# A change to a kernel

A Trainium2 kernel in Tile for eight cores. Each change is traced through the code before it is run; then its result is given, and at the end why.

## The inputs

From the reference program:

~~~python
kernel_name = 'mk_adj_ffn_d2_adj_r2_697c00'
~~~

The reference program's inputs, by name, type and shape, before any split over the cores:

~~~text
x: bfloat16 [2048, 256]
adj: bfloat16 [2048, 2048]
L0_ffn_gate_w: bfloat16 [64, 256]
L0_ffn_w1: bfloat16 [64, 256, 128]
L0_ffn_w3: bfloat16 [64, 256, 128]
L0_ffn_w2: bfloat16 [64, 128, 256]
L0_ffn_sw1: bfloat16 [256, 256]
L0_ffn_sw3: bfloat16 [256, 256]
L0_ffn_sw2: bfloat16 [256, 256]
L1_gnn_W_sa: bfloat16 [256, 256]
L1_gnn_a_sa: bfloat16 [1, 512]
L1_gnn_W_gcnb: bfloat16 [256, 256]
L1_gnn_b_gcnb: bfloat16 [256]
L1_gnn_Wa: bfloat16 [1, 512]
L1_gnn_ba: bfloat16 [1]
L1_gnn_Wb: bfloat16 [1, 512]
L1_gnn_bb: bfloat16 [1]
L1_ffn_Wg: bfloat16 [256, 8]
L1_ffn_W1: bfloat16 [8, 256, 256]
L1_ffn_b1: bfloat16 [8, 256]
L1_ffn_W2: bfloat16 [8, 256, 256]
L1_ffn_b2: bfloat16 [8, 256]
L1_ffn_gamma: bfloat16 [8, 256]
L1_ffn_beta: bfloat16 [8, 256]
~~~

## The kernel

This version passes the check below. Parts that the changes do not touch are left out, as marked.

~~~python
import numpy as np
import concourse.bass as bass
import concourse.tile as tile
from concourse import mybir
from concourse.libnrt import PhysicalAddress
from concourse.replica_groups import get_dma_mask_from_physical, logical_to_physical_core_id
BF = mybir.dt.bfloat16
F32 = mybir.dt.float32
FH = mybir.dt.float16
I32 = mybir.dt.int32
ALU = mybir.AluOpType
ACTF = mybir.ActivationFunctionType
AX = mybir.AxisListType.X
G = [list(range(8))]
CORES = ("core_a", "core_b", "hbm")
C = 24
CHUNKS = (0, 16), (16, 8)
CAP = 512
SYNC = mybir.DependencyInfo(mybir.DependencyClass.Sync, mybir.DependencyReason.DATA)
def input_shard_spec():
    return {"x": (CORES, None), "adj": (CORES, None)}
def kernel(tc, ins, outs):
    nc = tc.nc
    out = outs[0]
    V, S, T, P, SY = nc.vector, nc.scalar, nc.tensor, nc.gpsimd, nc.sync
# ... lines 26 to 31 left out
    ):
        def bank(dtype=F32):
            return ps.tile([128, 512] if dtype == F32 else [128, 1024], dtype, name="bank")
        ev1 = [sb.tile([128, 8, 258], FH, name=f"ev1{t}") for t in range(2)]
        cnta = sb.tile([128, 8, 64], BF, name="cnta")
        xr = [sb.tile([128, 8, 2, 8, n], FH, name=f"xr{l0}") for l0, n in CHUNKS]
        yr = [sb.tile([128, 6, 256], BF, name=f"yr{h}") for h in range(2)]
        ev3f = [sb.tile([128, 8, 130], F32, name=f"ev3_{t}") for t in range(2)]
        ev4 = [sb.tile([128, 8, 256], BF, name=f"ev4_{t}") for t in range(2)]
        x0 = sb.tile([128, 2, 256], BF, name="x0")
        adjn = sb.tile([128, 2, 2048], BF, name="adjn")
        adr = ins["adj"][:, :].rearrange("(t p) j -> p t j", p=128)
        SY.dma_start(out=x0[:], in_=ins["x"][:, :].rearrange("(t p) d -> p t d", p=128))
        gw = wp.tile([64, 256], BF, name="gw")
# ... lines 46 to 56 left out
        def gather(i, dst, src):
            inc = cc.remote_dma_broadcast_einops(dst, src, remote_sem=cc.sems[i], repeat="R p f -> S p R f")
            cc.wait_inc(cc.sems[i], inc, acquire=[dst])
        def alltoall(i, dst, src, pattern):
            inc = cc.remote_dma_broadcast_einops(dst, src, remote_sem=cc.sems[i], rearrange=pattern)
            cc.wait_inc(cc.sems[i], inc, acquire=[dst])
        iotaW = wp.tile([128, 512], BF, name="iotaW")
# ... lines 64 to 67 left out
        ones = wp.tile([128, 128], BF, name="ones")
        V.memset(ones[:], 1.0)
        nhalf = wp.tile([128, 16], F32, name="nhalf")
        V.memset(nhalf[:], -0.5)
        mine1 = [sb.tile([128, 258], FH, name=f"mine1{t}") for t in range(2)]
        for tt in range(2):
            V.memset(mine1[tt][:, 256:258], 1.0)
        identf = wp.tile([128, 128], F32, name="identf")
        P.memset(identf[:], 0.0)
        P.affine_select(out=identf[:], in_=identf[:], pattern=[[-1, 128]], compare_op=ALU.not_equal, fill=1.0, base=0, channel_multiplier=1)
        ident = wp.tile([128, 128], BF, name="ident")
        V.tensor_copy(out=ident[:], in_=identf[:])
        identh = wp.tile([128, 128], FH, name="identh")
        V.tensor_copy(out=identh[:], in_=identf[:])
        warm = wp.tile([128, 4], F32, name="warm")
        S.activation(out=warm[:, 0:1], in_=nhalf[:, 0:1], func=ACTF.Silu)
        gsu = wp.tile([64, 1], F32, name="gsu")
        gwc = wp.tile([64, 256], FH, name="gwc")
        S.activation(out=gwc[:], in_=gw[:], func=ACTF.Identity, scale=1.0 / 256, accum_out=gsu[:])
        gwT = wp.tile([128, 2, 64], FH, name="gwT")
        def keep_warm(n):
            pt = bank()
            for _ in range(n):
                T.matmul(pt[:], lhsT=iotaW[:, 0:128], rhs=iotaW[:], start=True, stop=True)
        def stats(src, name):
            st = rot.tile([128, 6], F32, name="bnst")
            mv = sb.tile([128, 2], F32, name=name + "mv")
            ve = sb.tile([128, 1], F32, name=name + "ve")
            rstd = sb.tile([128, 1], F32, name=name + "rs")
            V.bn_stats(out=st[:], in_=src)
            V.bn_aggr(out=mv[:], in_=st[:])
            V.tensor_scalar(out=ve[:], in0=mv[:, 1:2], scalar1=1e-5, scalar2=None, op0=ALU.add)
            P.tensor_tensor(out=rstd[:], in0=ve[:], in1=nhalf[:, 0:1], op=ALU.pow)
            return mv, rstd
        def normalize(dst, src, ms):
            V.tensor_scalar(out=dst, in0=src, scalar1=ms[0][:, 0:1], scalar2=ms[1][:], op0=ALU.subtract, op1=ALU.mult)
        ms = [stats(x0[:, tt, :], f"l0{tt}") for tt in range(2)]
        for tt in range(2):
            normalize(mine1[tt][:, 0:256], x0[:, tt, :], ms[tt])
            gather([0, 9][tt], ev1[tt][:], mine1[tt][:])
        V.tensor_scalar(out=gwc[:], in0=gw[:], scalar1=gsu[:], scalar2=None, op0=ALU.subtract)
        sent1 = wp.tile([128, 1], F32, name="sent1")
        gate1 = P.memset(sent1[:], 0.0)
        geB = [sb.tile([128, 2, 128], BF, name=f"geB{i}") for i in range(4)]
        for i in range(4):
            P.memset(geB[i][:].rearrange("p i m -> p (i m)").bitcast(F32), 0.0)
        upper = wp.tile([128, 128], BF, name="upper")
        P.affine_select(out=upper[:], in_=ones[:], pattern=[[1, 128]], compare_op=ALU.is_gt, fill=0.0, base=0, channel_multiplier=-1)
        iotaC = wp.tile([128, C, 8], BF, name="iotaC")
        P.iota(iotaC[:], pattern=[[1, C], [0, 8]], base=1, channel_multiplier=0, allow_small_or_imprecise_dtypes=True)
        PwT = sb.tile([128, 12, 256], BF, name="PwT")
        first, gates = [], [gate1]
        def load(name, shape, view, t=None):
            t = wp.tile(shape, BF, name=name) if t is None else t
            d = SY.dma_start(out=t[:] if not isinstance(t, bass.AP) else t, in_=view)
            if not first or (gates and gates[0] is not gate1 and len(first) == 1):
                tc.add_manual_dep(d.ins, gates[0].ins.name, SYNC, reason="behind the exchange")
                first.append(d)
            return t
        kp = "(k p) n -> p k n"
        rows = wp.tile([24, 128], BF, name="rows")
# ... lines 129 to 134 left out
        prev = wp.tile([128, 8], F32, name="prev")
        SY.dma_start(out=prev[:], in_=tri[bass.ds(pid, 1), :].broadcast_to([128, 8]))
        fw2 = wp.tile([128, 8, 2, 256], BF, name="fw2")
# ... lines 138 to 140 left out
        sw3 = load("sw3", [128, 2, 256], ins["L0_ffn_sw3"][:, :].rearrange("(p k) n -> p k n", k=2))
        w1 = load("w1", [128, 8, 2, 128], ins["L0_ffn_w1"][bass.ds(pid * 8, 8), :, :].rearrange("e (p k) h -> p e k h", k=2))
        w3 = load("w3", [128, 8, 2, 128], ins["L0_ffn_w3"][bass.ds(pid * 8, 8), :, :].rearrange("e (p k) h -> p e k h", k=2))
        w2 = load("w2", [128, 8, 256], ins["L0_ffn_w2"][bass.ds(pid * 8, 8), :, :].rearrange("e p d -> p e d"))
        sw2 = load("sw2", [128, 2, 256], ins["L0_ffn_sw2"][:, :].rearrange(kp, p=128))
        wg = wp.tile([128, 2, 258], BF, name="wg")
        load("", None, ins["L1_gnn_W_gcnb"][:, :].rearrange(kp, p=128), wg[:, :, 0:256])
        brow = wp.tile([128, 258], BF, name="brow")
# ... lines 149 to 154 left out
        b2c = wp.tile([128, 256], BF, name="b2c")
        P.memset(b2c[:], 0.0)
        fbeta = load("fbeta", [8, 256], ins["L1_ffn_beta"][:, :])
        fw1 = sb.tile([128, 8, 2, 256], BF, name="fw1", tag="mN")
        prevb = wp.tile([128, 8], BF, name="prevb")
        P.tensor_copy(out=prevb[:], in_=prev[:])
        junk = [sb.tile([128, 2048], BF, name=f"junk{t}", tag=f"he{t}") for t in range(2)]
        cntq = sb.tile([128, 2, 4], F32, name="cntq")
        adjT = sb.tile([128, 16, 256], BF, name="adjT")
        maskN = sb.tile([128, 16, 256], BF, name="maskN")
        maskP = sb.tile([128, 16, 256], BF, name="maskP", tag="mN")
        for q in range(4):
            pt = bank(BF)
            for kk in range(4):
                for tt in range(2):
                    k = q * 4 + kk
                    T.transpose(pt[:, kk * 256 + tt * 128: kk * 256 + tt * 128 + 128], adjn[:, tt, k * 128:(k + 1) * 128], ident[:])
            S.copy(out=adjT[:, q * 4:(q + 1) * 4, :].rearrange("p k i -> p (k i)"), in_=pt[:])
            V.tensor_single_scalar(out=maskP[:, q * 4:(q + 1) * 4, :], in_=adjT[:, q * 4:(q + 1) * 4, :], scalar=0.0, op=ALU.is_gt)
            for tt in range(2):
                V.tensor_scalar(out=junk[0][:, 0:512], in0=adjn[:, tt, q * 512:(q + 1) * 512], scalar1=0.0, scalar2=0.0, op0=ALU.is_gt, op1=ALU.add, accum_out=cntq[:, tt, q:q + 1])
        cnt = sb.tile([128, 2], F32, name="cnt")
        asum = sb.tile([128, 2], F32, name="asum")
        rsq = sb.tile([128, 2], F32, name="rsq")
        rdeg = sb.tile([128, 2], F32, name="rdeg")
        arat = sb.tile([128, 2], F32, name="arat")
        S.activation(out=junk[1][:], in_=adjn[:, 0, :], func=ACTF.Identity, accum_out=asum[:, 0:1])
        asum2 = sb.tile([128, 1], F32, name="asum2")
        S.activation(out=junk[1][:, 0:1024], in_=adjn[:, 1, 1024:2048], func=ACTF.Identity, accum_out=asum2[:])
        V.tensor_reduce(out=cnt[:], in_=cntq[:], axis=AX, op=ALU.add)
        V.tensor_scalar(out=cnt[:], in0=cnt[:], scalar1=1e-24, scalar2=None, op0=ALU.max)
        P.tensor_tensor(out=rsq[:], in0=cnt[:], in1=nhalf[:, 0:2], op=ALU.pow)
        V.tensor_scalar(out=junk[0][:, 0:1024], in0=adjn[:, 1, 0:1024], scalar1=1.0, scalar2=0.0, op0=ALU.mult, op1=ALU.add, accum_out=asum[:, 1:2])
        V.tensor_tensor(out=asum[:, 1:2], in0=asum[:, 1:2], in1=asum2[:], op=ALU.add)
        V.tensor_tensor(out=rdeg[:], in0=cnt[:], in1=rsq[:], op=ALU.mult)
        V.tensor_tensor(out=rdeg[:], in0=rdeg[:], in1=asum[:], op=ALU.add)
        V.reciprocal(out=rdeg[:], in_=rdeg[:])
        V.tensor_tensor(out=arat[:], in0=rdeg[:], in1=rsq[:], op=ALU.mult)
        pa = [bank() for _ in range(2)]
        pm = [bank() for _ in range(2)]
        def mix(pb, w, t, tt):
            for r in range(8):
                T.matmul(pb[tt][:, 0:256], lhsT=w[:, 2 * r + t, tt * 128:(tt + 1) * 128], rhs=ev1[t][:, r, 0:256], start=(t == 0 and r == 0), stop=(t == 1 and r == 7))
# ... lines 198 to 200 left out
        S.copy(out=gwT[:].rearrange("p k e -> p (k e)"), in_=pt[:, 0:128])
        sel = wp.tile([128, 8, 128], BF, name="sel")
        S.copy(out=sel[:], in_=ident[:, 0:8].unsqueeze(2).broadcast_to([128, 8, 128]))
        ws = wp.tile([128, 8, 2], F32, name="ws")
        def mean_w2(e, ks=(0, 1)):
            for k in ks:
                jk = rot.tile([128, 256], BF, name="jk", bufs=1)
                S.activation(out=jk[:], in_=fw2[:, e, k, :], func=ACTF.Identity, scale=1.0 / 256, accum_out=ws[:, e, k:k + 1])
        def centre(e, eng=None, ks=(0, 1)):
            for k in ks:
                (eng or V).tensor_scalar(out=fw2[:, e, k, :], in0=fw2[:, e, k, :], scalar1=ws[:, e, k:k + 1], scalar2=1.0, op0=ALU.subtract, op1=ALU.mult)
        for e in range(2):
            mean_w2(e)
        vf = wp.tile([128, 2, 2], F32, name="vf")
        jvs = []
        for k in range(2):
            for j in range(2):
                jv = rot.tile([128, 256], F32, name="rf", bufs=4) if k == 0 else sb.tile([128, 256], F32, name=f"jv{j}", tag=f"x2h{j}")
                P.tensor_tensor(out=jv[:], in0=wsa[:, k, :], in1=abc[:, j * 256:(j + 1) * 256], op=ALU.mult)
                jvs.append((jv, k, j))
        for r in range(8):
            for tt in range(2):
                for pb, w in ((pm, maskP), (pa, adjT)):
                    T.matmul(pb[tt][:, 0:256], lhsT=w[:, 2 * r, tt * 128:(tt + 1) * 128], rhs=ev1[0][:, r, 0:256], start=(r == 0), stop=False)
        rT = wp.tile([128, 24], BF, name="rT")
        pt = bank(BF)
        T.transpose(pt[:, 0:24], rows[:], ident[0:24, 0:24])
        V.tensor_copy(out=rT[:], in_=pt[:, 0:24])
        for tt in range(2):
            mix(pm, maskP, 1, tt)
            if tt == 0:
                mix(pa, adjT, 1, 0)
        x1 = [sb.tile([128, 256], F32, name=f"x1{t}") for t in range(2)]
        x1h = [sb.tile([128, 256], FH, name=f"x1h{t}") for t in range(2)]
        xn1 = [sb.tile([128, 256], FH, name=f"xn1{t}") for t in range(2)]
        xR1 = sb.tile([128, 2, 256], FH, name="xR1")
        xT1 = sb.tile([128, 2, 256], FH, name="xT1")
        top = [sb.tile([128, 8], F32, name=f"top{t}") for t in range(2)]
        A = [sb.tile([128, 64], BF, name=f"A{t}") for t in range(2)]
        hrs = [sb.tile([128, 1], F32, name=f"hrs{t}") for t in range(2)]
        nmr = [sb.tile([128, 1], F32, name=f"nmr{t}") for t in range(2)]
        pl = [None, None]
        def lnT(src, dst, tt, xT, inter, eng=None):
            pt = bank(FH)
            for k in range(2):
                T.transpose(pt[:, k * 128:(k + 1) * 128], dst[:, (slice(k, 256, 2) if inter else slice(k * 128, (k + 1) * 128))], identh[:])
            (S.copy if eng is None else eng.tensor_copy)(out=xT[:, :, tt * 128:(tt + 1) * 128], in_=pt[:, 0:256].rearrange("p (k t) -> p k t", k=2))
        ms = [None, None]
        u1 = [rot.tile([128, 256], F32, name="rf", bufs=4) for _ in range(2)]
        posf = sb.tile([128, 2, 64], BF, name="posf")
        cntb = sb.tile([128, 64], BF, name="cntb")
        Pm = [sb.tile([128, 8 * C * 8], BF, name=f"Pm{t}") for t in range(2)]
        def chunk(tt, ch):
            l0, n = CHUNKS[ch]
            return Pm[tt][:, l0 * 64:(l0 + n) * 64].rearrange("p (s l e) -> p s l e", s=8, e=8)
        ngm = [sb.tile([128, 1], F32, name=f"ngm{t}") for t in range(2)]
        ve1 = [sb.tile([128, 1], F32, name=f"ve1{t}") for t in range(2)]
        mv1 = [sb.tile([128, 2], F32, name=f"mv1{t}") for t in range(2)]
        rs1 = [sb.tile([128, 1], F32, name=f"rs1{t}") for t in range(2)]
        st1 = [sb.tile([128, 6], F32, name=f"st1{t}") for t in range(2)]
        def rows1(tt):
            V.scalar_tensor_tensor(out=x1h[tt][:], in0=pa[tt][:, 0:256], scalar=rdeg[:, tt:tt + 1], in1=u1[tt][:], op0=ALU.mult, op1=ALU.add)
        def sum1(tt):
            V.scalar_tensor_tensor(out=u1[tt][:], in0=pm[tt][:, 0:256], scalar=arat[:, tt:tt + 1], in1=x0[:, tt, :], op0=ALU.mult, op1=ALU.add)
        def rstd1(tt):
            V.tensor_scalar(out=ve1[tt][:], in0=mv1[tt][:, 1:2], scalar1=1e-5, scalar2=None, op0=ALU.add)
            V.tensor_scalar(out=ngm[tt][:], in0=mv1[tt][:, 0:1], scalar1=-1.0, scalar2=None, op0=ALU.mult)
            P.tensor_tensor(out=rs1[tt][:], in0=ve1[tt][:], in1=nhalf[:, 0:1], op=ALU.pow)
            P.tensor_tensor(out=nmr[tt][:], in0=ngm[tt][:], in1=rs1[tt][:], op=ALU.mult)
            P.tensor_scalar(out=hrs[tt][:], in0=rs1[tt][:], scalar1=0.5, scalar2=1.0, op0=ALU.mult, op1=ALU.mult)
        def logits1(tt):
            pl[tt] = bank()
            for k in range(2):
                T.matmul(pl[tt][:, 0:64], lhsT=xR1[:, k, tt * 128:(tt + 1) * 128], rhs=gwT[:, k, :], start=(k == 0), stop=(k == 1))
        def top1(tt):
            V.max(out=top[tt][:], in_=pl[tt][:, 0:64])
        def pick1(tt):
            V.tensor_scalar(out=A[tt][:], in0=pl[tt][:, 0:64], scalar1=top[tt][:, 1:2], scalar2=None, op0=ALU.is_ge)
        def norm1(tt):
            S.activation(out=xn1[tt][:], in_=x1h[tt][:], func=ACTF.Identity, scale=rs1[tt][:], bias=nmr[tt][:])
        def onehot(ch, tt):
            l0, n = CHUNKS[ch]
            pv = posf[:, tt, :].rearrange("p (s e) -> p s e", e=8).unsqueeze(2).broadcast_to([128, 8, n, 8])
            V.tensor_tensor(out=chunk(tt, ch), in0=iotaC[:, l0:l0 + n, :].unsqueeze(1).broadcast_to([128, 8, n, 8]), in1=pv, op=ALU.is_equal)
        def position(pp, tt):
            V.scalar_tensor_tensor(out=posf[:, tt, :], in0=pp[:, 0:64], scalar=1.0, in1=A[tt][:], op0=ALU.add, op1=ALU.mult)
        sum1(0)
        V.tensor_single_scalar(out=maskN[:, 0:4, :], in_=adjT[:, 0:4, :], scalar=0.0, op=ALU.not_equal)
        rows1(0)
        V.tensor_single_scalar(out=maskN[:, 4:8, :], in_=adjT[:, 4:8, :], scalar=0.0, op=ALU.not_equal)
        lnT(None, x1h[0], 0, xR1, False)
        mean_w2(2)
        mean_w2(3, (0,))
        centre(0, P, (0,))
        mix(pa, adjT, 1, 1)
        sum1(1)
        V.bn_stats(out=st1[0][:], in_=x1h[0][:])
        logits1(0)
        keep_warm(2)
        V.bn_aggr(out=mv1[0][:], in_=st1[0][:])
        rstd1(0)
        rows1(1)
        lnT(None, x1h[1], 1, xR1, False)
        keep_warm(2)
        V.bn_stats(out=st1[1][:], in_=x1h[1][:])
        top1(0)
        V.bn_aggr(out=mv1[1][:], in_=st1[1][:])
# ... lines 308 to 311 left out
        pp0 = bank()
        T.matmul(pp0[:, 0:64], lhsT=upper[:], rhs=A[0][:], start=True, stop=True)
        keep_warm(2)
        top1(1)
        position(pp0, 0)
        pick1(1)
        onehot(0, 0)
        pp1 = bank()
        T.matmul(pp1[:, 0:64], lhsT=upper[:], rhs=A[1][:], start=True, stop=False)
        T.matmul(pp1[:, 0:64], lhsT=ones[:], rhs=A[0][:], start=False, stop=True)
        position(pp1, 1)
        onehot(0, 1)
        ppc = bank()
        T.matmul(ppc[:, 0:64], lhsT=ones[:], rhs=A[0][:], start=True, stop=False)
        T.matmul(ppc[:, 0:64], lhsT=ones[:], rhs=A[1][:], start=False, stop=True)
        keep_warm(2)
        norm1(1)
        S.copy(out=cntb[:], in_=ppc[:, 0:64])
        gather(1, cnta[:], cntb[:])
        sg = sb.tile([128, 2, 2], F32, name="sg")
        for tt in range(2):
            S.activation(out=sg[:, tt, :], in_=top[tt][:, 0:2], func=ACTF.Tanh, scale=hrs[tt][:])
        mean_w2(3, (1,))
        centre(0, P, (1,))
        centre(1, P, (0,))
        onehot(1, 0)
        onehot(1, 1)
        mxf = sb.tile([128, 1], F32, name="mxf")
        V.tensor_reduce(out=mxf[:], in_=cntb[:], axis=AX, op=ALU.max)
        mxi = sb.tile([128, 1], I32, name="mxi")
        V.tensor_copy(out=mxi[:], in_=mxf[:])
        ssum = sb.tile([128, 2], F32, name="ssum")
        wd = sb.tile([128, 2], F32, name="wd")
        Wr = sb.tile([128, 2, 64], F32, name="Wr")
        Wt = sb.tile([128, 2, 64], BF, name="Wt")
        gpos = sb.tile([128, 2, 64], F32, name="gpos")
        xg = [sb.tile([128, 8, 2, 8, n], FH, name=f"xg{l0}") for l0, n in CHUNKS]
        V.scalar_tensor_tensor(out=x1[0][:], in0=pa[0][:, 0:256], scalar=rdeg[:, 0:1], in1=u1[0][:], op0=ALU.mult, op1=ALU.add)
        for i, (ch, s0, sn, kd) in enumerate(((0, 0, 4, 0), (0, 0, 4, 1), (0, 4, 4, 0), (0, 4, 4, 1), (1, 0, 8, 0), (1, 0, 8, 1))):
            pg = bank()
# ... lines 352 to 358 left out
            if i == 1:
                b2s = wp.tile([8, 1], F32, name="b2s")
                S.activation(out=b2c[0:8, :], in_=fb2[:], func=ACTF.Identity, scale=1.0 / 256, accum_out=b2s[:])
            if i == 2:
                V.tensor_scalar(out=sg[:], in0=sg[:], scalar1=0.5, scalar2=0.5, op0=ALU.mult, op1=ALU.add)
                V.tensor_reduce(out=ssum[:], in_=sg[:], axis=AX, op=ALU.add)
                V.tensor_tensor(out=wd[:], in0=sg[:, :, 0], in1=sg[:, :, 1], op=ALU.subtract)
                V.scalar_tensor_tensor(out=x1[1][:], in0=pa[1][:, 0:256], scalar=rdeg[:, 1:2], in1=u1[1][:], op0=ALU.mult, op1=ALU.add)
        gates[0] = gate2 = P.memset(sent1[:], 0.0)
        load("", None, ins["L1_ffn_W1"][:, :, :].rearrange("e (k p) h -> p e k h", p=128), fw1[:])
        fgam = load("fgam", [128, 8, 256], ins["L1_ffn_gamma"][:, :].unsqueeze(0).broadcast_to([128, 8, 256]))
        V.tensor_scalar(out=ssum[:], in0=ssum[:], scalar1=1e-20, scalar2=0.4, op0=ALU.add, op1=ALU.mult)
        V.reciprocal(out=ssum[:], in_=ssum[:])
# ... lines 372 to 374 left out
        for tt in range(2):
            V.tensor_scalar(out=Wr[:, tt, :], in0=pl[tt][:, 0:64], scalar1=top[tt][:, 0:1], scalar2=wd[:, tt:tt + 1], op0=ALU.is_equal, op1=ALU.mult)
        for tt in range(2):
            V.scalar_tensor_tensor(out=Wr[:, tt, :], in0=A[tt][:], scalar=sg[:, tt, 1:2], in1=Wr[:, tt, :], op0=ALU.mult, op1=ALU.add)
        for tt in range(2):
            V.tensor_tensor(out=gpos[:, tt, :], in0=poff[:, 0:64], in1=posf[:, tt, :], op=ALU.add)
        for tt in range(2):
            V.tensor_scalar(out=Wr[:, tt, :], in0=Wr[:, tt, :], scalar1=ssum[:, tt:tt + 1], scalar2=None, op0=ALU.mult)
        V.scalar_tensor_tensor(out=Wt[:], in0=gpos[:], scalar=float(CAP), in1=Wr[:], op0=ALU.is_le, op1=ALU.mult)
        mx = nc.values_load(mxi[0:1, 0:1], min_val=0, max_val=256)
        for tt in range(2):
            lnT(None, xn1[tt], tt, xT1, True)
        with tc.If(mx > C):
            Wo = sb.tile([128, 64, 2], F32, name="Wo")
            V.scalar_tensor_tensor(out=Wo[:].rearrange("p e t -> p t e"), in0=posf[:], scalar=float(C), in1=Wt[:], op0=ALU.is_gt, op1=ALU.mult)
            with tc.For_i(0, 64) as e:
                l1 = sb.tile([128, 2, 128], BF, name="l1")
                l3 = sb.tile([128, 2, 128], BF, name="l3")
                l2 = sb.tile([128, 256], BF, name="l2")
                SY.dma_start(out=l1[:], in_=ins["L0_ffn_w1"][bass.ds(e, 1), :, :].rearrange("o (p k) h -> p (o k) h", k=2))
                SY.dma_start(out=l3[:], in_=ins["L0_ffn_w3"][bass.ds(e, 1), :, :].rearrange("o (p k) h -> p (o k) h", k=2))
                SY.dma_start(out=l2[:], in_=ins["L0_ffn_w2"][bass.ds(e, 1), :, :].rearrange("o p d -> p (o d)"))
                wo = sb.tile([128, 2], F32, name="wo")
                V.tensor_copy(out=wo[:], in_=Wo[:, bass.ds(e, 1), :].rearrange("p o t -> p (o t)"))
                ph = bank()
                for i, w in enumerate((l1, l3)):
                    for k in range(2):
                        T.matmul(ph[:, i * 256:(i + 1) * 256], lhsT=w[:, k, :], rhs=xT1[:, k, :], start=(k == 0), stop=(k == 1))
                so = sb.tile([128, 256], F32, name="so")
                S.activation(out=so[:], in_=ph[:, 0:256], func=ACTF.Silu)
                go = sb.tile([128, 256], BF, name="go")
                V.tensor_tensor(out=go[:], in0=so[:], in1=ph[:, 256:512], op=ALU.mult)
                pq = bank()
                for tt in range(2):
                    T.matmul(pq[:, tt * 256:(tt + 1) * 256], lhsT=go[:, tt * 128:(tt + 1) * 128], rhs=l2[:], start=True, stop=True)
                    V.scalar_tensor_tensor(out=x1[tt][:], in0=pq[:, tt * 256:(tt + 1) * 256], scalar=wo[:, tt:tt + 1], in1=x1[tt][:], op0=ALU.mult, op1=ALU.add)
        with tc.If(mx > C):
            Wo = sb.tile([128, 64, 2], F32, name="Wo")
            V.scalar_tensor_tensor(out=Wo[:].rearrange("p e t -> p t e"), in0=posf[:], scalar=float(C), in1=Wt[:], op0=ALU.is_gt, op1=ALU.mult)
            with tc.For_i(0, 64) as e:
                l1 = sb.tile([128, 2, 128], BF, name="l1")
                l3 = sb.tile([128, 2, 128], BF, name="l3")
                l2 = sb.tile([128, 256], BF, name="l2")
                SY.dma_start(out=l1[:], in_=ins["L0_ffn_w1"][bass.ds(e, 1), :, :].rearrange("o (p k) h -> p (o k) h", k=2))
                SY.dma_start(out=l3[:], in_=ins["L0_ffn_w3"][bass.ds(e, 1), :, :].rearrange("o (p k) h -> p (o k) h", k=2))
                SY.dma_start(out=l2[:], in_=ins["L0_ffn_w2"][bass.ds(e, 1), :, :].rearrange("o p d -> p (o d)"))
                wo = sb.tile([128, 2], F32, name="wo")
                V.tensor_copy(out=wo[:], in_=Wo[:, bass.ds(e, 1), :].rearrange("p o t -> p (o t)"))
                ph = bank()
                for i, w in enumerate((l1, l3)):
                    for k in range(2):
                        T.matmul(ph[:, i * 256:(i + 1) * 256], lhsT=w[:, k, :], rhs=xT1[:, k, :], start=(k == 0), stop=(k == 1))
                so = sb.tile([128, 256], F32, name="so")
                S.activation(out=so[:], in_=ph[:, 0:256], func=ACTF.Silu)
                go = sb.tile([128, 256], BF, name="go")
                V.tensor_tensor(out=go[:], in0=so[:], in1=ph[:, 256:512], op=ALU.mult)
                pq = bank()
                for tt in range(2):
                    T.matmul(pq[:, tt * 256:(tt + 1) * 256], lhsT=go[:, tt * 128:(tt + 1) * 128], rhs=l2[:], start=True, stop=True)
                    V.scalar_tensor_tensor(out=x1[tt][:], in0=pq[:, tt * 256:(tt + 1) * 256], scalar=wo[:, tt:tt + 1], in1=x1[tt][:], op0=ALU.mult, op1=ALU.add)
        gs = sb.tile([128, 2, 256], BF, name="gs")
        for h in range(2):
            p1 = bank()
            for k in range(2):
                T.matmul(p1[:, 0:256], lhsT=sw1[:, k, h * 128:(h + 1) * 128], rhs=xT1[:, k, :], start=(k == 0), stop=(k == 1))
            for k in range(2):
                T.matmul(p1[:, 256:512], lhsT=sw3[:, k, h * 128:(h + 1) * 128], rhs=xT1[:, k, :], start=(k == 0), stop=(k == 1))
            sl = rot.tile([128, 384], F32, name="sl")
            S.activation(out=sl[:, 0:256], in_=p1[:, 0:256], func=ACTF.Silu)
            V.tensor_tensor(out=gs[:, h, :], in0=sl[:, 0:256], in1=p1[:, 256:512], op=ALU.mult)
        centre(1, V, (1,))
        V.tensor_single_scalar(out=maskN[:, 8:12, :], in_=adjT[:, 8:12, :], scalar=0.0, op=ALU.not_equal)
        V.tensor_single_scalar(out=maskN[:, 12:16, :], in_=adjT[:, 12:16, :], scalar=0.0, op=ALU.not_equal)
        keep_warm(3)
        Pw = [sb.tile([128, 8 * C * 8], BF, name=f"Pw{t}") for t in range(2)]
        def weigh(eng, tt, ch):
            l0, n = CHUNKS[ch]
            o = Pw[tt][:, l0 * 64:(l0 + n) * 64]
            if ch == 0:
                views = [(
                    o.rearrange("p (e s l) -> p e s l", e=8, s=8),
                    chunk(tt, ch).rearrange("p s l e -> p e s l"),
                    Wt[:, tt, :].rearrange("p (s e) -> p e s", e=8),
                )]
            else:
                views = [(
                    o.rearrange("p (g s b l) -> p b g s l", g=4, s=8, b=2)[:, b],
                    chunk(tt, ch).rearrange("p s l (g b) -> p b g s l", b=2)[:, b],
                    Wt[:, tt, :].rearrange("p (s g b) -> p b g s", g=4, b=2)[:, b],
                ) for b in range(2)]
            for dst, src, w in views:
                eng.tensor_tensor(out=dst, in0=src, in1=w.unsqueeze(3).broadcast_to(list(src.shape)), op=ALU.mult)
        pq = {}
        def pw_transposes(g):
            pt = pq[g] = bank(BF)
            for i in range(4):
                for tt in range(2):
                    T.transpose(pt[:, i * 256 + tt * 128: i * 256 + tt * 128 + 128], Pw[tt][:, (4 * g + i) * 128:(4 * g + i + 1) * 128], ident[:])
        def pw_copy(eng, g, i=0, n=4):
            (V.tensor_copy if eng is V else S.copy)(out=PwT[:, 4 * g + i:4 * g + i + n, :].rearrange("p e t -> p (e t)"), in_=pq[g][:, i * 256:(i + n) * 256])
            if i + n == 4:
                del pq[g]
        geA = [sb.tile([128, 2, 128], BF, name=f"geA{i}") for i in range(4)]
        ye = [sb.tile([128, 6, 256], BF, name=f"ye{h}") for h in range(2)]
        ups = {}
        def up(e2, ch):
            if ch == 0:
                ups[e2] = bank(), bank()
            p1, p3 = ups[e2]
            n = 8 * CHUNKS[ch][1]
            for i in range(2):
                e = e2 * 2 + i
                for w, pb in ((w1, p1), (w3, p3)):
                    o = pb[:, 256 * ch + i * n:256 * ch + (i + 1) * n]
                    for k in range(2):
                        T.matmul(o, lhsT=w[:, e, k, :], rhs=xr[ch][:, :, k, e, :], start=(k == 0), stop=(k == 1))
            if ch == 0:
                return
            del ups[e2]
            sl = rot.tile([128, 384], F32, name="sl")
            S.activation(out=sl[:], in_=p1[:, 0:384], func=ACTF.Silu)
            V.tensor_tensor(out=geA[e2][:].rearrange("p i m -> p (i m)"), in0=sl[:, 0:256], in1=p3[:, 0:256], op=ALU.mult)
            for i in range(2):
                a, b = (t.rearrange("p (r l) -> p r l", r=8) for t in (sl[:, 256 + i * 64:320 + i * 64], p3[:, 256 + i * 64:320 + i * 64]))
                V.tensor_tensor(out=geB[e2][:, i, :].rearrange("p (r b l) -> p r b l", r=8, b=2)[:, :, i, :], in0=a, in1=b, op=ALU.mult)
        def vsum(i):
            jv, k, j = jvs[i]
            S.activation(out=jv[:], in_=jv[:], func=ACTF.Identity, accum_out=vf[:, k, j:j + 1])
        def down(e2):
            y, j = ye[e2 // 2], e2 % 2
            py = bank()
            for i in range(2):
                T.matmul(py[:, i * 256:(i + 1) * 256], lhsT=geA[e2][:, i, :], rhs=w2[:, 2 * e2 + i, :], start=True, stop=True)
            S.copy(out=y[:, 2 * j:2 * j + 2, :].rearrange("p e d -> p (e d)"), in_=py[:])
            py = bank()
            for i in range(2):
                T.matmul(py[:, 0:256], lhsT=geB[e2][:, i, :], rhs=w2[:, 2 * e2 + i, :], start=(i == 0), stop=(i == 1))
            V.tensor_copy(out=y[:, 4 + j, :], in_=py[:, 0:256])
        def back(h):
            alltoall(3 + h, yr[h][:].rearrange("p c d -> p (c d)"), ye[h][:].rearrange("p c d -> p (c d)"), "R (S a) f -> S (R a) f")
# ... lines 515 to 522 left out
        po = [bank() for _ in range(2)]
        for tt in range(2):
            ts = slice(tt * 128, (tt + 1) * 128)
            for h in range(2):
                T.matmul(po[tt][:, 0:256], lhsT=gs[:, h, ts], rhs=sw2[:, h, :], start=(h == 0), stop=False)
        down(0)
        weigh(V, 0, 1)
        up(2, 0)
        up(2, 1)
        vsum(2)
        down(1)
        back(0)
        weigh(P, 1, 1)
# ... lines 536 to 548 left out
        def combine(h, tt, ch):
            for i in range(2 if ch else 4):
                T.matmul(po[tt][:, 0:256], lhsT=PwT[:, 8 + 2 * h + i if ch else 4 * h + i, tt * 128:(tt + 1) * 128], rhs=yr[h][:, 4 * ch + i, :], start=False, stop=(h == 1 and ch == 1 and i == 1))
        for ch in range(2):
            for tt in range(2):
                combine(0, tt, ch)
        S.activation(out=warm[:, 2:3], in_=warm[:, 0:1], func=ACTF.Exp)
        vh = wp.tile([128, 2, 4], BF, name="vh")
        vl = wp.tile([128, 2, 4], BF, name="vl")
        V.tensor_copy(out=vh[:, :, 0:2], in_=vf[:])
        V.tensor_copy(out=vh[:, :, 2], in_=rT[:, 18:20])
        V.tensor_copy(out=vh[:, :, 3], in_=rT[:, 22:24])
        V.memset(vl[:], 0.0)
        V.tensor_tensor(out=vl[:, :, 0:2], in0=vf[:], in1=vh[:, :, 0:2], op=ALU.subtract)
        centre(2)
        mean_w2(4)
        x2 = [sb.tile([128, 256], F32, name=f"x2{t}") for t in range(2)]
        mine3f = [sb.tile([128, 130], F32, name=f"mine3{t}") for t in range(2)]
        mine3 = [m[:].bitcast(FH) for m in mine3f]
        ms = [None, None]
        for tt in range(2):
            for ch in range(2):
                combine(1, tt, ch)
        nvs = wp.tile([128, 4], F32, name="nvs")
        pv = bank()
        for i, (vv, k) in enumerate(((vh, 0), (vh, 1), (vl, 0), (vl, 1))):
            T.matmul(pv[:, 0:4], lhsT=ones[:], rhs=vv[:, k, :], start=(i == 0), stop=(i == 3))
        xT2 = sb.tile([128, 2, 256], FH, name="xT2")
        sc = [sb.tile([128, 4], F32, name=f"sc{t}") for t in range(2)]
        scc = [sb.tile([128, 2], F32, name=f"scc{t}") for t in range(2)]
        epsi = sb.tile([128, 2], F32, name="epsi")
        xR2 = sb.tile([128, 2, 256], FH, name="xR2")
        st2 = [sb.tile([128, 6], F32, name=f"st2{t}", tag=f"st1{t}") for t in range(2)]
        mv2 = [sb.tile([128, 2], F32, name=f"mv2{t}", tag=f"mv1{t}") for t in range(2)]
        ve2 = [sb.tile([128, 1], F32, name=f"ve2{t}", tag=f"ve1{t}") for t in range(2)]
        rs2 = [sb.tile([128, 1], F32, name=f"rs2{t}", tag=f"rs1{t}") for t in range(2)]
        psc = [None, None]
        pr2 = [None, None]
        def rows2(tt):
            V.tensor_tensor(out=x2[tt][:], in0=po[tt][:, 0:256], in1=x1[tt][:], op=ALU.add)
        def transpose2(tt):
            pr2[tt] = bank()
            for k in range(2):
                T.transpose(pr2[tt][:, k * 128:(k + 1) * 128], x2[tt][:, k * 128:(k + 1) * 128], identf[:])
        def copy2(tt):
            S.copy(out=xR2[:, :, tt * 128:(tt + 1) * 128], in_=pr2[tt][:, 0:256].rearrange("p (k t) -> p k t", k=2))
        def project2(tt):
            psc[tt] = bank()
            i = 0
            for k in range(2):
                for vv in (vh, vl):
                    T.matmul(psc[tt][:, 0:4], lhsT=xR2[:, k, tt * 128:(tt + 1) * 128], rhs=vv[:, k, :], start=(i == 0), stop=(i == 3))
                    i += 1
        def raw2(tt):
            V.scalar_tensor_tensor(out=sc[tt][:], in0=nvs[:], scalar=mv2[tt][:, 0:1], in1=psc[tt][:, 0:4], op0=ALU.mult, op1=ALU.add)
        def rstd2(tt):
            V.tensor_scalar(out=ve2[tt][:], in0=mv2[tt][:, 1:2], scalar1=1e-5, scalar2=None, op0=ALU.add)
            P.tensor_tensor(out=rs2[tt][:], in0=ve2[tt][:], in1=nhalf[:, 0:1], op=ALU.pow)
        def scale2(tt):
            V.tensor_scalar(out=sc[tt][:], in0=sc[tt][:], scalar1=rs2[tt][:], scalar2=None, op0=ALU.mult)
        def score2(tt):
            V.tensor_scalar(out=scc[tt][:], in0=sc[tt][:, 0:2], scalar1=80.0, scalar2=-80.0, op0=ALU.min, op1=ALU.max)
            S.activation(out=mine3f[tt][:, 128:129], in_=scc[tt][:, 1:2], func=ACTF.Exp, scale=-1.0)
            S.activation(out=mine3f[tt][:, 129:130], in_=scc[tt][:, 1:2], func=ACTF.Exp, scale=-0.01)
        psl = bank()
        L99 = sb.tile([128, 256], BF, name="L99")
        def left(tt):
            T.transpose(psl[:, tt * 128:(tt + 1) * 128], scc[tt][:, 0:1].broadcast_to([128, 128]), identf[:])
            S.activation(out=L99[:, tt * 128:(tt + 1) * 128], in_=psl[:, tt * 128:(tt + 1) * 128], func=ACTF.Exp, scale=-0.99)
        rows2(0)
        transpose2(0)
        copy2(0)
        V.bn_stats(out=st2[0][:], in_=x2[0][:])
        rows2(1)
        V.bn_aggr(out=mv2[0][:], in_=st2[0][:])
        V.tensor_scalar(out=nvs[:], in0=pv[:, 0:4], scalar1=-1.0, scalar2=None, op0=ALU.mult)
        rstd2(0)
        V.bn_stats(out=st2[1][:], in_=x2[1][:])
        keep_warm(1)
        project2(0)
        keep_warm(1)
        transpose2(1)
        V.bn_aggr(out=mv2[1][:], in_=st2[1][:])
# ... lines 632 to 645 left out
        gather(6, ev3f[1][:], mine3f[1][:])
        keep_warm(3)
        x2h = [sb.tile([128, 256], F32, name=f"x2h{t}") for t in range(2)]
        for tt in range(2):
            P.tensor_scalar(out=x2h[tt][:], in0=x2[tt][:], scalar1=0.5, scalar2=1.0, op0=ALU.add, op1=ALU.mult)
        P.tensor_scalar(out=b2c[0:8, :], in0=fb2[:], scalar1=b2s[:], scalar2=1.0, op0=ALU.subtract, op1=ALU.mult)
        centre(3)
        mean_w2(5)
        b1f = wp.tile([128, 16], F32, name="b1f")
        V.tensor_copy(out=b1f[:], in_=rT[:, 0:16])
        V.tensor_copy(out=wg[:, :, 256], in_=rT[:, 16:18])
        V.tensor_copy(out=wg[:, :, 257], in_=rT[:, 20:22])
        V.tensor_scalar(out=wg[:], in0=wg[:], scalar1=16.0, scalar2=None, op0=ALU.mult)
        eT = [sb.tile([128, 8, 256], BF, name=f"eT{t}", tag=f"he{t}") for t in range(2)]
        adjTv = adjT[:].rearrange("p (r t) i -> p t r i", t=2)
        maskv = maskN[:].rearrange("p (r t) i -> p t r i", t=2)
        ev3 = [m[:].bitcast(FH) for m in ev3f]
        tsT = sb.tile([128, 2, 256], FH, name="tsT")
        exT = sb.tile([128, 2, 256], BF, name="exT")
        x3 = [sb.tile([128, 256], F32, name=f"x3{t}") for t in range(2)]
        at = [sb.tile([128, 2], F32, name=f"at{t}") for t in range(2)]
        ca = [sb.tile([128, 1], F32, name=f"ca{t}") for t in range(2)]
        es = [sb.tile([128, 1], F32, name=f"es{t}") for t in range(2)]
        t1 = [rot.tile([128, 256], F32, name="rf", bufs=4) for _ in range(2)]
        def edge(t, r):
            V.tensor_tensor(out=eT[t][:, r, :], in0=et[t, r][:], in1=maskv[:, t, r, :], op=ALU.mult)
        et = {}
        la = {}
        def products(t, kinds):
            for r, k in enumerate(kinds):
                if k == "W":
                    la[t, r] = rot.tile([128, 256], BF, name="rb", bufs=6)
                    S.mul(out=la[t, r][:], in_=L99[:], mul=ev3f[t][:, r, 128:129])
                    S.mul(out=eT[t][:, r, :], in_=maskv[:, t, r, :], mul=ev3f[t][:, r, 129:130])
        def edges(t, kinds, hook=None):
            late = None
            for r, k in enumerate(kinds):
# ... lines 683 to 690 left out
                et[t, r] = rot.tile([128, 256], BF, name="rb", bufs=6)
# ... lines 692 to 702 left out
        def tile(tt):
            return slice(tt * 128, (tt + 1) * 128)
        def neighbours(t, tt, r):
            for kd in range(2):
                T.matmul(pT[tt][kd][:, 0:128], lhsT=ev3[t][:, r, kd * 128:(kd + 1) * 128], rhs=adjTv[:, t, r, tile(tt)], start=(t == 0 and r == 0), stop=(t == 1 and r == 7))
        def attend(t, tt, r, start=False, stop=False):
            for kd in range(2):
                T.matmul(pE[tt][kd][:, 0:128], lhsT=ev3[t][:, r, kd * 128:(kd + 1) * 128], rhs=eT[t][:, r, tile(tt)], start=start, stop=stop)
            T.matmul(pS[tt][:, 0:1], lhsT=eT[t][:, r, tile(tt)], rhs=ones[:, 0:1], start=start, stop=stop)
        def copyT(tt):
            p = pT.pop(tt)
            for kd in range(2):
                S.mul(out=tsT[:, kd, tile(tt)], in_=p[kd][:, 0:128], mul=1.0 / 16)
        def projectB(tt):
            pB[tt] = bank()
            for kd in range(2):
                T.matmul(pB[tt][:, 0:258], lhsT=tsT[:, kd, tile(tt)], rhs=wg[:, kd, :], start=(kd == 0), stop=False)
            T.matmul(pB[tt][:, 0:258], lhsT=sel[:, 0, :], rhs=brow[:], start=False, stop=True)
        def gates3(tt):
            V.tensor_tensor(out=at[tt][:], in0=pB[tt][:, 256:258], in1=sc[tt][:, 2:4], op=ALU.add)
            S.activation(out=at[tt][:], in_=at[tt][:], func=ACTF.Tanh, scale=0.5)
        def scaleB(tt):
            V.tensor_scalar(out=at[tt][:], in0=at[tt][:], scalar1=0.5, scalar2=0.5, op0=ALU.mult, op1=ALU.add)
            S.mul(out=t1[tt][:], in_=pB.pop(tt)[:, 0:256], mul=at[tt][:, 1:2])
        def copyE(tt):
            V.tensor_copy(out=exT[:, 0, tile(tt)], in_=pE[tt][0][:, 0:128])
            (V.tensor_copy if tt else S.copy)(out=exT[:, 1, tile(tt)], in_=pE[tt][1][:, 0:128])
            V.scalar_tensor_tensor(out=es[tt][:], in0=epsi[:, tt:tt + 1], scalar=1e-5, in1=pS[tt][:, 0:1], op0=ALU.mult, op1=ALU.add)
        def norm3(tt):
            V.reciprocal(out=es[tt][:], in_=es[tt][:])
            V.tensor_tensor(out=ca[tt][:], in0=at[tt][:, 0:1], in1=es[tt][:], op=ALU.mult)
            del pE[tt], pS[tt]
        def projectA(tt):
            pA[tt] = bank()
            for kd in range(2):
                T.matmul(pA[tt][:, 0:256], lhsT=exT[:, kd, tile(tt)], rhs=wsa[:, kd, :], start=(kd == 0), stop=(kd == 1))
        xm = [sb.tile([128, 256], FH, name=f"xm{t}") for t in range(2)]
        xmT = sb.tile([128, 2, 256], FH, name="xmT")
        gate = [sb.tile([128, 8], F32, name=f"gate{t}") for t in range(2)]
        gb = [sb.tile([128, 8], BF, name=f"gb{t}") for t in range(2)]
        gateT = [sb.tile([8, 128], BF, name=f"gateT{t}") for t in range(2)]
        hT, py, po4 = {}, {}, [None, None]
        t2 = [rot.tile([128, 256], F32, name="rf", bufs=4) for _ in range(2)]
        st3 = [sb.tile([128, 6], F32, name=f"st3{t}", tag=f"st1{t}") for t in range(2)]
        mv3 = [sb.tile([128, 2], F32, name=f"mv3{t}", tag=f"mv1{t}") for t in range(2)]
        ve3 = [sb.tile([128, 1], F32, name=f"ve3{t}", tag=f"ve1{t}") for t in range(2)]
        rs3 = [sb.tile([128, 1], F32, name=f"rs3{t}", tag=f"rs1{t}") for t in range(2)]
        def rows3(tt):
            V.scalar_tensor_tensor(out=x3[tt][:], in0=t2[tt][:], scalar=0.5, in1=x2h[tt][:], op0=ALU.mult, op1=ALU.add)
        def rstd3(tt):
            V.tensor_scalar(out=ve3[tt][:], in0=mv3[tt][:, 1:2], scalar1=1e-5, scalar2=None, op0=ALU.add)
            P.tensor_tensor(out=rs3[tt][:], in0=ve3[tt][:], in1=nhalf[:, 0:1], op=ALU.pow)
        def mixAB(tt):
            V.scalar_tensor_tensor(out=t2[tt][:], in0=pA.pop(tt)[:, 0:256], scalar=ca[tt][:], in1=t1[tt][:], op0=ALU.mult, op1=ALU.add)
        def tanhAB(tt):
            S.activation(out=t2[tt][:], in_=t2[tt][:], func=ACTF.Tanh, scale=0.5)
        pT[0] = [bank(), bank()]
        pT[1] = [bank(), bank()]
# ... lines 761 to 770 left out
        for tt in range(2):
            S.activation(out=epsi[:, tt:tt + 1], in_=scc[tt][:, 0:1], func=ACTF.Exp, scale=0.01)
        pE[0] = [bank(), bank()]
        pS[0] = bank()
# ... lines 775 to 779 left out
        edges(1, "PXPWXPXW", lambda: gates3(0))
        for i, r in enumerate((1, 0, 3, 2, 4, 6, 5, 7)):
            attend(1, 0, r, stop=(i == 7))
            if i in (3, 4, 5):
# ... lines 784 to 807 left out
        V.bn_stats(out=st3[0][:], in_=x3[0][:])
        V.bn_aggr(out=mv3[0][:], in_=st3[0][:])
# ... lines 810 to 821 left out
        def tail3a(tt=1):
            g4, gm, gsum = rts[0]
            S.activation(out=g4[:], in_=g4[:], func=ACTF.Exp)
            V.bn_stats(out=st3[tt][:], in_=x3[tt][:])
            V.bn_aggr(out=mv3[tt][:], in_=st3[tt][:])
            V.tensor_tensor(out=g4[:], in0=g4[:], in1=gm[:], op=ALU.mult)
            rstd3(tt)
            V.tensor_reduce(out=gsum[:], in_=g4[:], axis=AX, op=ALU.add)
            V.reciprocal(out=gsum[:], in_=gsum[:])
            normalize(xm[1][:], x3[1][:], (mv3[1], rs3[1]))
            V.tensor_scalar(out=gate[0][:], in0=g4[:], scalar1=gsum[:], scalar2=None, op0=ALU.mult)
            V.tensor_scalar(out=gb[0][:], in0=g4[:], scalar1=gsum[:], scalar2=None, op0=ALU.mult)
        rts = {}
        def router_front(tt, between=None):
# ... lines 836 to 839 left out
            rt = sb.tile([128, 8], F32, name=f"rt{tt}")
            gm = sb.tile([128, 8], F32, name=f"gm{tt}")
            g4 = sb.tile([128, 8], F32, name=f"g4{tt}")
            gsum = sb.tile([128, 1], F32, name=f"gsum{tt}")
# ... lines 844 to 851 left out
        def router_mid(tt):
            g4, gm, gsum = rts[tt]
            V.tensor_tensor(out=g4[:], in0=g4[:], in1=gm[:], op=ALU.mult)
        def router_sum(tt):
            g4, gm, gsum = rts[tt]
            V.tensor_reduce(out=gsum[:], in_=g4[:], axis=AX, op=ALU.add)
        def router_back(tt):
            g4, gm, gsum = rts[tt]
            V.reciprocal(out=gsum[:], in_=gsum[:])
            V.tensor_scalar(out=gate[tt][:], in0=g4[:], scalar1=gsum[:], scalar2=None, op0=ALU.mult)
            V.tensor_scalar(out=gb[tt][:], in0=g4[:], scalar1=gsum[:], scalar2=None, op0=ALU.mult)
        def beta(tt):
            pt = bank(BF)
            T.transpose(pt[0:8, 0:128], gb[tt][:], ident[:])
            S.copy(out=gateT[tt][:], in_=pt[0:8, 0:128])
        def hidden(tt, e, defer=False):
            late = []
            ts = slice(tt * 128, (tt + 1) * 128)
            for i in range(2):
                ph = bank()
                h = hT[tt, e + i] = rot.tile([128, 2, 128], BF, name=f"hT{i}")
# ... lines 873 to 886 left out
        def project(tt, e):
            p = py[tt, e] = [bank(), bank()] if (tt, e) == last else [bank()] * 2
            vs = rot.tile([128, 2], F32, name="vs")
            r = rs4[tt, e] = rot.tile([128, 2], F32, name="rs4")
# ... lines 891 to 895 left out
            for i in range(2):
                sq = rot.tile([128, 256], BF, name="rb", bufs=6)
# ... lines 898 to 903 left out
        def scale(tt, e, between=None):
            for i in range(2):
                if i and between:
                    between()
                z = zs[tt, e + i] = rot.tile([128, 256], BF, name="z", bufs=6)
                V.scalar_tensor_tensor(out=z[:], in0=py[tt, e][i][:, i * 256:(i + 1) * 256], scalar=rs4[tt, e][:, i:i + 1], in1=fgam[:, e + i, :], op0=ALU.mult, op1=ALU.mult)
        dg = [sb.tile([128, 128], BF, name=f"dg{i}") for i in range(2)]
        def scale_last():
            tt, e = last
            for i in range(2):
                if i:
                    V.tensor_tensor(out=rs4[1, 4][:], in0=rs4[1, 4][:], in1=gate[1][:, 4:6], op=ALU.mult)
                z = zs[tt, e + i] = rot.tile([128, 256], BF, name="z", bufs=6)
                V.tensor_tensor(out=z[:], in0=py[tt, e][i][:, i * 256:(i + 1) * 256], in1=fgam[:, e + i, :], op=ALU.mult)
        def diagonals():
            tt, e = last
            for i in range(2):
                V.tensor_scalar(out=dg[i][:], in0=ident[:], scalar1=rs4[tt, e][:, i:i + 1], scalar2=gate[tt][:, e + i:e + i + 1], op0=ALU.mult, op1=ALU.mult)
        def accumulate(tt, e):
            if e == 0:
                po4[tt] = bank()
            if e == 4:
                T.matmul(po4[tt][:, 0:256], lhsT=gateT[tt][:], rhs=fbeta[:], start=False, stop=False)
            for i in range(2):
                T.matmul(po4[tt][:, 0:256], lhsT=(dg[i] if (tt, e) == last else ident)[:], rhs=zs[tt, e + i][:], start=(e + i == 0), stop=(e + i == 7))
        def phys(arm, rank):
            return PhysicalAddress.from_phys(logical_to_physical_core_id(arm.logical - arm.logical % 8 + rank, arm.node_id_4), node_id=arm.node_id_4)
        def finish(tt):
            m4 = sb.tile([128, 256], BF, name=f"mine4{tt}")
# ... lines 933 to 981 left out
~~~

## The check

Each version is built for the chip and then run in the instruction-level simulator with its race detector on. The run must end, and the outputs must be finite and agree with the reference within bounds. A version can fail by a data race, a semaphore race, a deadlock, NaN or inf, wrong values, a read of memory that it has not written, or a refusal by the build. The simulator fills memory that was never written with NaN and refuses most reads of bytes that still belong to an earlier tile. Tile gives a tile its slot at its first write; tiles of one tag take their slots in the order in which the code first writes them, while other ready work may be reordered; a deadlock over slots is found when the kernel is built.

## Change 1, to the kernel above

~~~diff
--- before.py
+++ after.py
@@ -408,30 +408,6 @@
                 for tt in range(2):
                     T.matmul(pq[:, tt * 256:(tt + 1) * 256], lhsT=go[:, tt * 128:(tt + 1) * 128], rhs=l2[:], start=True, stop=True)
                     V.scalar_tensor_tensor(out=x1[tt][:], in0=pq[:, tt * 256:(tt + 1) * 256], scalar=wo[:, tt:tt + 1], in1=x1[tt][:], op0=ALU.mult, op1=ALU.add)
-        with tc.If(mx > C):
-            Wo = sb.tile([128, 64, 2], F32, name="Wo")
-            V.scalar_tensor_tensor(out=Wo[:].rearrange("p e t -> p t e"), in0=posf[:], scalar=float(C), in1=Wt[:], op0=ALU.is_gt, op1=ALU.mult)
-            with tc.For_i(0, 64) as e:
-                l1 = sb.tile([128, 2, 128], BF, name="l1")
-                l3 = sb.tile([128, 2, 128], BF, name="l3")
-                l2 = sb.tile([128, 256], BF, name="l2")
-                SY.dma_start(out=l1[:], in_=ins["L0_ffn_w1"][bass.ds(e, 1), :, :].rearrange("o (p k) h -> p (o k) h", k=2))
-                SY.dma_start(out=l3[:], in_=ins["L0_ffn_w3"][bass.ds(e, 1), :, :].rearrange("o (p k) h -> p (o k) h", k=2))
-                SY.dma_start(out=l2[:], in_=ins["L0_ffn_w2"][bass.ds(e, 1), :, :].rearrange("o p d -> p (o d)"))
-                wo = sb.tile([128, 2], F32, name="wo")
-                V.tensor_copy(out=wo[:], in_=Wo[:, bass.ds(e, 1), :].rearrange("p o t -> p (o t)"))
-                ph = bank()
-                for i, w in enumerate((l1, l3)):
-                    for k in range(2):
-                        T.matmul(ph[:, i * 256:(i + 1) * 256], lhsT=w[:, k, :], rhs=xT1[:, k, :], start=(k == 0), stop=(k == 1))
-                so = sb.tile([128, 256], F32, name="so")
-                S.activation(out=so[:], in_=ph[:, 0:256], func=ACTF.Silu)
-                go = sb.tile([128, 256], BF, name="go")
-                V.tensor_tensor(out=go[:], in0=so[:], in1=ph[:, 256:512], op=ALU.mult)
-                pq = bank()
-                for tt in range(2):
-                    T.matmul(pq[:, tt * 256:(tt + 1) * 256], lhsT=go[:, tt * 128:(tt + 1) * 128], rhs=l2[:], start=True, stop=True)
-                    V.scalar_tensor_tensor(out=x1[tt][:], in0=pq[:, tt * 256:(tt + 1) * 256], scalar=wo[:, tt:tt + 1], in1=x1[tt][:], op0=ALU.mult, op1=ALU.add)
         gs = sb.tile([128, 2, 256], BF, name="gs")
         for h in range(2):
             p1 = bank()
@@ -442,10 +418,6 @@
             sl = rot.tile([128, 384], F32, name="sl")
             S.activation(out=sl[:, 0:256], in_=p1[:, 0:256], func=ACTF.Silu)
             V.tensor_tensor(out=gs[:, h, :], in0=sl[:, 0:256], in1=p1[:, 256:512], op=ALU.mult)
-        centre(1, V, (1,))
-        V.tensor_single_scalar(out=maskN[:, 8:12, :], in_=adjT[:, 8:12, :], scalar=0.0, op=ALU.not_equal)
-        V.tensor_single_scalar(out=maskN[:, 12:16, :], in_=adjT[:, 12:16, :], scalar=0.0, op=ALU.not_equal)
-        keep_warm(3)
         Pw = [sb.tile([128, 8 * C * 8], BF, name=f"Pw{t}") for t in range(2)]
         def weigh(eng, tt, ch):
             l0, n = CHUNKS[ch]
@@ -526,6 +498,9 @@
             for h in range(2):
                 T.matmul(po[tt][:, 0:256], lhsT=gs[:, h, ts], rhs=sw2[:, h, :], start=(h == 0), stop=False)
         down(0)
+        centre(1, V, (1,))
+        V.tensor_single_scalar(out=maskN[:, 12:16, :], in_=adjT[:, 12:16, :], scalar=0.0, op=ALU.not_equal)
+        V.tensor_single_scalar(out=maskN[:, 8:12, :], in_=adjT[:, 8:12, :], scalar=0.0, op=ALU.not_equal)
         weigh(V, 0, 1)
         up(2, 0)
         up(2, 1)
~~~

### Trace

1. The hunks in order.
   - Hunk one deletes the second of two identical `with tc.If(mx > C)` blocks. It touches `Wo`, `l1`, `l3`, `l2`, `wo`, `so`, `go` in pool `sb`, two `bank()` tiles per trip (`ph`, `pq`), the `x1[tt]` accumulation, and three SY loads per trip.
   - Hunk two deletes, before `Pw`, `centre(1, V, (1,))`, the two `maskN` writes (8:12 and 12:16) and `keep_warm(3)`, which is one `bank()` and three matmuls.
   - Hunk three adds, after `down(0)` and before `weigh(V, 0, 1)`, the same `centre` and the same two `maskN` writes, now 12:16 first. `keep_warm(3)` does not come back.

2. Removed block: what values does it leave? With `mx <= 24` neither block runs, so `x1` is unchanged by the removal. With `mx > 24`, each block runs 64 trips. Trip 0 loads expert 0, trip 31 expert 31, trip 63 expert 63, and each adds `pq * wo` to `x1[tt]`, with `wo` zero for tokens at positions up to 24. The mask `posf > C` selects the tokens that do not fit the 24 slots held by `iotaC`, whose values run from 1 to 24. One pass therefore adds each overflow token once, and two passes add it twice. The remaining single block gives the sum that the slot layout calls for. Removal leaves finite results right on either branch.

3. Removed block: does a later line need something written only there? `Wo`, `l1`, `l2`, `l3`, `wo`, `so`, `go` are read only inside their own block. The Python name `pq` is rebound by `pq = {}` before `pw_transposes`, and that line survives. `mx` comes from `values_load` ahead of the first block and is still used there. `x1` is first written by the two `scalar_tensor_tensor` lines in the six-step loop, before either block. No later name is left undefined.

4. Removed block: which waits go with it? The block acts as one scheduling unit and its reads of `x1`, `xT1`, `posf`, `Wt` order it against their producers. Does a later reader rely on it? `rows2` reads `x1[tt]` directly, and Tile tracks that read against the surviving writers. The `gs` loop reads `xT1`, written by `lnT` through `S.copy`, again tracked directly. `weigh` reads `Wt` and `Pm`, each with its own writer on V. A matmul reading `sw2` depends on the SY load of `sw2`. None of these dependencies passes through the deleted block.

5. Remote traffic: could a core now run ahead and let a peer overwrite something? The destinations are `ev1`, `cnta`, `xr`, `yr`, `ev3f` and `ev4`, each allocated under its own name with no shared `tag`. `yr[h]` is written by `alltoall(3 + h, ...)` on `cc.sems[3]` and `cc.sems[4]`, and `combine` reads it afterwards through the `acquire=[dst]` of `cc.wait_inc`. The diff changes no index into `cc.sems` and no increment. The overflow block held no remote operation, so an earlier arrival meets no earlier tenant in the destinations whose allocations are printed.

6. `keep_warm(3)`: its bank receives three matmuls of 512 fp32 columns with `start=True, stop=True` and is never read. Removing it takes one tenant out of the `bank` sequence and extends no other tenant's life. Could a slot cycle appear? At this place `p1` of the `gs` loop is released after the `V.tensor_tensor` into `gs`, and later banks queue as before with one competitor fewer. The matmuls that remain carry their own `start` flags, and the Trainium skill's PSUM page says that a first matmul clears the bank's written bits over the quadrants it writes. No accumulating chain relied on the warm-up's bits: `po[tt]` opens with `start=(h == 0)`, `down` with `start=True` or `i == 0`. Only array warmth is affected, which is speed.

7. Moved `centre(1, V, (1,))`: it reads `fw2[:, 1, 1, :]` and `ws[:, 1, 1:2]` and writes `fw2[:, 1, 1, :]` in place. `ws[:, 1, 1]` is written by `mean_w2(1)` in the `for e in range(2)` loop, long before either place. ScalarE's read of uncentred `fw2` there precedes the overwrite, and Tile holds that write-after-read. `centre(1, P, (0,))` touches `k = 0` only, so its 256 columns are disjoint. The operation is SBUF to SBUF with an fp32 `[128,1]` scalar and an immediate, unchanged in form. Is `fw2` of expert 1 read between the old and the new place? The printed lines there define `weigh`, `up`, `down`, `back`, and use `w1`, `w2`, `w3`, `gs`, `sw2`; none names `fw2`. Lines 515 to 522 are left out and are not guessed at.

8. Moved `maskN` writes: slices 12:16 and 8:12 read `adjT` and write 4 × 256 bf16 elements per partition each. `adjT` is completed by the `S.copy` for q = 0 to 3 early on and is not rewritten in the printed code. The slices are disjoint, so swapping them changes no byte. The union with 0:4 and 4:8 written near `sum1(0)` and `rows1(0)` still covers all sixteen.

9. First reader of `maskN`: `maskv = maskN[:].rearrange(...)` appears after `gather(6, ...)`, and `products` and `edge` index it as `maskv[:, t, r]`, that is k = 2r + t. For r = 0 this is k = 0 or 1, for r = 4 it is 8 or 9, for r = 7 it is 14 or 15. Slices 8:16 are written after `down(0)`, ahead of `down(1)`, `combine`, `rows2` and `gather(6)`. The body of `edges` is partly left out, yet the view it uses is made after the writes. Is `maskN` confused with tag `mN`? That tag belongs to `fw1` and `maskP`; `maskN` is created with no tag, so it keeps its own slot.

10. Neighbours of the added instructions on V: before them is `V.tensor_copy(out=y[:, 4 + j, :], in_=py[...])` inside `down(0)`, after them the two `tensor_tensor` operations of `weigh(V, 0, 1)`. Could the insertion form a cycle? The three operations wait only for `ws`, `fw2` and `adjT`, all finished earlier, and nothing that `down(0)` produces waits for them. `weigh(V, 0, 1)` merely runs later on V; its consumers wait by tracked dependencies. They use single tensor inputs, so the two-tensor quadrant hang of the Trainium skill's VectorE page cannot start from them; every operand starts at partition 0.

11. Space: no tile is added, one bank tenant and no new name disappear, so no pool grows.

12. Weighing. The riskiest access is the later read of `maskv` for k = 8 to 15, because its writer moved past several stages; the two `V.tensor_single_scalar` lines after `down(0)` still precede `maskv = maskN[:]...` in program order and Tile orders the read behind them. The duplicate overflow block is either skipped or redundant, so its loss cannot spoil a value. No fault was found in the printed lines, and the forecast is that this version passes.

Verdict before the run: it passes the check (chance of passing: 96 in 100).

### Result

The version passed the check.

## Why change 1 passed

A near version read memory that it had not written, or went out of bounds:

~~~text
concourse.bass_interp.WorkerFailure: Worker process crashed during simulation: 1 (exit code 1), 2 (exit code 1), 3 (exit code 1), 4 (exit code 1), 5 (exit code 1), 6 (exit code 1), 7 (exit code 1), 8 (exit code 1)
Worker 1 raised RuntimeError: Attempt to read data for sbuf tensor maskN_251 (id: 71) accessed memory that's uninitialized
(The other workers' errors are in this exception's `raised`, and on stderr.)
~~~

From that version to this one:

~~~diff
--- before.py
+++ after.py
@@ -501,4 +501,5 @@
         centre(1, V, (1,))
         V.tensor_single_scalar(out=maskN[:, 12:16, :], in_=adjT[:, 12:16, :], scalar=0.0, op=ALU.not_equal)
+        V.tensor_single_scalar(out=maskN[:, 8:12, :], in_=adjT[:, 8:12, :], scalar=0.0, op=ALU.not_equal)
         weigh(V, 0, 1)
         up(2, 0)
~~~

The place most easily broken is the coverage of `maskN`. It is written in four slices: 0:4 and 4:8 near `sum1(0)` and `rows1(0)`, and 8:12 and 12:16 later. Change 1 removes the last two before `Pw` and adds both again after `down(0)`, in reversed order.

The line that keeps it right is `V.tensor_single_scalar(out=maskN[:, 8:12, :], in_=adjT[:, 8:12, :], ...)`. `maskv` views all sixteen slices with k = 2r + t, so k = 8 to 11 are r = 4 and 5. Among the readers for those r is `edge`, which reads `maskv[:, t, r, :]`; the loop that chooses the kinds is partly left out. The reads come after `gather(6, ...)`, later in program order than the write, and Tile makes a tracked read wait for its writer.

The near version differs only by lacking this line. Its message, `Attempt to read data for sbuf tensor maskN_251 (id: 71) accessed memory that's uninitialized`, fits: slices 8:12 had no writer. It names no slice and no reading instruction; the reader is likely one of the `maskv` lines.

The rule, from the check's description, is that unwritten memory must as a rule not be read. The slices are disjoint and `adjT` is complete, so their order changes no byte. That simulator pass settles nothing about a chip.

The trace in hindsight. The forecast was right. Step 8 decided it: 0:4, 4:8, 8:12 and 12:16 recount to all sixteen slices, and step 9 placed the writes before `maskv` is read.

Three claims are false and one is not shown. Step 3 puts both first writes of `x1` in the six-step loop; `x1[0]` is written just before that loop, and only `x1[1]` inside it, at `i == 2`. Step 11 counts one bank tenant gone; the deleted block's `ph` and `pq` go too, as step 1 lists. Step 12 calls the duplicate block redundant when it runs; by step 2 it would add the overflow a second time, so its loss would change those values and correct them. The claim not shown is in step 10, which says "all finished earlier" of `ws`, `fw2` and `adjT`; the code shows their writers issued earlier, and completion is held by tracked waits, not by issue order.

Step 9's reader lines inside `edges` and step 7's gap rest partly on left-out lines, as step 7 says. The result settles, for the simulator, the doubts about a slot cycle, the lost warm-up bank and the moved `fw2` write. The removed block's arithmetic for `mx > C` is settled only if the test's inputs take that branch, which the result does not show.

To carry over. When slice-wise initialisation of a tile is moved or reordered, list the slices written before and after and check that their union still covers every index the later view reads.
